# A change to a kernel

A Trainium2 kernel in raw Bass. Each change is traced through the code before it is run; then its result is given, and at the end why.

## The inputs

The reference program's inputs, by name, type and shape:

~~~text
x: float32 [64, 64, 1024]
itok_B_78_3631: int32 [64]
itok_B_0_7: int32 [64]
itok_B_2182_4065: int32 [64]
_lenS: int32 [64]
L0_cond_log_dt: float32 [64]
L0_cond_C: float32 [64, 64, 2]
L0_cond_log_A_real: float32 [64, 64]
L0_cond_A_imag: float32 [64, 64]
L0_cond_D: float32 [64]
L1_cond_W_sess: float32 [8, 64, 128]
L1_cond_b_sess: float32 [8, 128]
L1_cond_W2: float32 [128, 64]
L1_cond_b2: float32 [64]
~~~

## The kernel

This version passes the check below. Parts that the changes do not touch are left out, as marked.

~~~python
import math
from contextlib import ExitStack
import concourse.bass as bass
from concourse import mybir
F32 = mybir.dt.float32
F32R = mybir.dt.float32r
I32 = mybir.dt.int32
F16 = mybir.dt.float16
ALU = mybir.AluOpType
ACT = mybir.ActivationFunctionType
B, C, T = 64, 64, 1024
N = 64
HID, SESS = 128, 8
P = 128
HALF = T // 2
CH = T // P
DUOS = CH // 2
SPLIT = CH - 3
RAD = 32
KPAD = T + P
QUAD = 4
ROUNDS = C // QUAD
AHEAD = 2
GROUP = 8
BODIES = C // GROUP
PAIRS = C // 2
PG = GROUP // 2
STEPS = 2 * PAIRS
LEAD = 3
EARLY = C - 16
XRING = 6
DIRECT = C - 4
ZRING = 4
MAGIC = 1.5 * 2.0 ** 23
TURN = 6.283185
INV_TURN = 1.0 / (2.0 * math.pi)
LN2_HI = 0.693359375
LN2_LO = math.log(2.0) - LN2_HI
def need(eng, sem, value):
    if isinstance(value, int) and value <= 0:
        return
    eng.wait_ge(sem, value)
def build_program(nc, x, len1, sid, len2, chans, log_dt, cc, log_a, a_imag, dskip, w_sess, b_sess, w2, b2, out):
    kr = nc.dram_tensor("kr", (C, KPAD), F32, kind="Internal").ap()
    xcd = nc.dram_tensor("xcd", (B, C, T), F32, kind="Internal").ap()
    xc_rows = xcd.rearrange("b c t -> (b c) t")
    out_rows = out.rearrange("b c t -> (b c) t")
    toeplitz = bass.AP(kr.tensor, 0, [[KPAD, C], [1, P], [1, T]])
    def chunk_rows(rows, q, h, g):
        view = bass.AP(rows.tensor, 0, [[2 * T, PAIRS], [T, 2], [P, 2], [C * T, B], [2 * P, DUOS], [1, P]])
        return view[bass.ds(q, 1), h, g ^ h].rearrange("q b m t -> (q b) m t")
    ctx = ExitStack()
    with ctx:
        def sb(name, shape, dt=F32):
            return ctx.enter_context(nc.sbuf_tensor(name, shape, dt))
        def sem(name):
            return ctx.enter_context(nc.semaphore(name))
        ident = sb("ident", [P, P])
        row_t = sb("row_t", [P, T], F16)
        len1_i = sb("len1_i", [P, 1], I32)
        limit = sb("limit", [P, 2])
        sids = sb("sids", [1, B], I32)
        cols = sb("cols", [P, PAIRS, 4])
        w2_s = sb("w2_s", [HID, C])
        b2_col = sb("b2_col", [P, 1])
        ones = sb("ones", [P, P])
        duo_i = sb("duo_i", [P, DUOS, P], I32)
        chan_i = sb("chan_i", [P, 1], I32)
        chan_of = sb("chan_of", [P, 1])
        ints = sb("ints", [P, 3, B], I32)
        ints_f = sb("ints_f", [P, 3, B])
        sess_i = sb("sess_i", [SESS, 1], I32)
        sess_of = sb("sess_of", [SESS, 1])
        onehot = sb("onehot", [SESS, B])
        bs = sb("bs", [SESS, HID])
        la = sb("la", [C, N])
        ai = sb("ai", [C, N])
        ccs = sb("ccs", [C, N, 2])
        ld = sb("ld", [C, 1])
        power = sb("power", [C, 1], I32)
        tiny = sb("tiny", [C, 4])
        dt_c = sb("dt_c", [C, 1])
        small = sb("small", [C, 18, N])
        stack = sb("stack", [C, 4, P])
        zrow = sb("zrow", [C, P])
        exps_i = sb("exps_i", [P, 2, RAD], I32)
        exps = sb("exps", [P, 2, RAD])
        par = sb("par", [P, 4, C])
        phase = sb("phase", [P, 4])
        mag = sb("mag", [P, 2, C, RAD])
# ... lines 91 to 98 left out
        xin = sb("xin", [P, XRING, 2, DUOS, P])
        keep = sb("keep", [P, 2, DUOS * P], I32)
        unit = sb("unit", [P, 1])
        wf = sb("wf", [P, GROUP, T])
        wh = sb("wh", [P, 4, T], F32R)
        wl = sb("wl", [P, 4, T], F32R)
        xh = sb("xh", [P, 2, 2, CH * B], F32R)
        xl = sb("xl", [P, 2, 2, CH * B], F32R)
        xf = sb("xf", [P, 2, 2, CH * B])
        xc = sb("xc", [P, PG, T])
        hid = wf[:, 4:8].rearrange("p k (b t) -> p k b t", b=2)
        tmask = sb("tmask", [P, 2, HALF], F16)
        z = sb("z", [P, ZRING, T])
        wb = sb("wb", [P, PAIRS, HID])
        ws = sb("ws", [P, SESS, HID])
        row_i = xc[:, PG - 1, :].bitcast(I32)
        ps_t = ctx.enter_context(nc.psum_tensor("ps_t", [P, 2, 512], F32))
        ps_y = ctx.enter_context(nc.psum_tensor("ps_y", [P, 4, 512], F32))
        ps_k = ctx.enter_context(nc.psum_tensor("ps_k", [P, 2, 512], F32))
        ps_o = ps_t
        ps_row = ps_k
        ps_h = ps_y[:].rearrange("p (s b) t -> p s b t", b=2)
        in_ld = sem("in_ld")
        in_la = sem("in_la")
        in_ai = sem("in_ai")
        in_len1 = sem("in_len1")
        in_ints = sem("in_ints")
        in_sids = sem("in_sids")
# ... lines 127 to 147 left out
        k_done = sem("k_done")
        krow_done = sem("krow_done")
# ... lines 150 to 154 left out
        tables_done = sem("tables_done")
# ... lines 156 to 167 left out
        conv_done = sem("conv_done")
        y_done = sem("y_done")
        unit_done = sem("unit_done")
        d_ready = sem("d_ready")
        y_stored = [sem(f"y_stored{n}") for n in range(XRING)]
        direct_rows = [sem(f"direct_rows{n}") for n in range(2)]
        xc_loaded = [sem(f"xc_loaded{n}") for n in range(PG)]
        in_ws = sem("in_ws")
        wb_masked = sem("wb_masked")
        row_done = sem("row_done")
        mm1_done = sem("mm1_done")
        hid_done = sem("hid_done")
        mm2_done = sem("mm2_done")
        tmask_done = sem("tmask_done")
        z_done = sem("z_done")
        out_done = sem("out_done")
        last_out = sem("last_out")
        stored = [sem(f"stored{n}") for n in range(ZRING)]
        xc_pairs = xc_rows.rearrange("(q b c) t -> b c q t", b=2, c=C)
        def load_rows(queue, b, channels, done):
            queue.dma_start(xc[b * C + channels.start:b * C + channels.stop, 0:2, :], xc_pairs[b, channels, 0:2, :]
                            ).then_inc(done, 16)
        def store_part(queue, q, h, g):
            queue.dma_start(chunk_rows(xcd, q, h, g), xin[g * B:(g + 1) * B, q % XRING, h]
                            ).then_inc(y_stored[q % XRING], 16)
        def move_part(queue, c, g, n):
            h = c % 2
            to = xc[c:c + C + 1:C, n, :].rearrange("b (m v t) -> b m v t", v=2, t=P)[:, :, g ^ h, :]
            queue.dma_start(to, xin[g * B + 2 * n:g * B + 2 * n + 2, (c // 2) % XRING, h]
                            ).then_inc(direct_rows[n], 16)
        def finish_last(queue, g):
            for h in range(2):
                queue.wait_ge(y_done, C - 1 + h)
                move_part(queue, C - 2 + h, g, 0)
                if h == 0:
                    move_part(queue, C - 2 + h, g, 1)
                store_part(queue, PAIRS - 1, h, g)
                if h == 1:
                    move_part(queue, C - 2 + h, g, 1)
        def stores_of(n, pairs):
            return 64 * len(range(n, pairs, XRING))
        block = ctx.enter_context(nc.Block())
        def bodies_of(body):
            for i in range(BODIES):
                body(i)
        def blocks(w, n, odd):
            own = w[:, n, :].rearrange("p (m v t) -> p m v t", v=2, t=P)
            return own[:, :, 1, :] if odd else own[:, 1:, 0, :]
        def krows(j):
            return j if j <= AHEAD else AHEAD + (j - AHEAD) * QUAD
        def makes(i):
            return not isinstance(i, int) or i < BODIES - 1
        def pair_exists(i, k):
            return not isinstance(i, int) or PG * i + k < PAIRS
        def decays_left(i):
            return not isinstance(i, int) or i + 2 < BODIES
        MAKER = 5
        def angles(eng, own_engine, j):
            TT, TS = own_engine.tensor_tensor, own_engine.tensor_scalar
            own = par[:, 0, bass.ds(j * QUAD, QUAD)]
            need(eng, e_done, j * 1)
            TT(turns[:], own.unsqueeze(1).unsqueeze(3).to_broadcast([P, 2, QUAD, RAD]),
               exps[:].unsqueeze(2).to_broadcast([P, 2, QUAD, RAD]), ALU.mult).then_inc(maker, 1)
            eng.wait_ge(maker, j * MAKER + 1)
            TS(nearest[:, 0:2], turns[:], phase[:, 0:1], MAGIC, ALU.add, ALU.add).then_inc(maker, 1)
            TS(nearest[:, 2], turns[:, 1], phase[:, 1:2], MAGIC, ALU.add, ALU.add).then_inc(maker, 1)
        def decay_arguments(own_engine, own, done):
            own_engine.tensor_tensor(
                mag[:, :, own, :], par[:, 1, own].unsqueeze(1).unsqueeze(3).to_broadcast([P, 2, GROUP, RAD]),
                exps[:].unsqueeze(2).to_broadcast([P, 2, GROUP, RAD]), ALU.mult).then_inc(done, 1)
        @block.sync
        def _(sp):
            sp.dma_start(ld[:], log_dt.rearrange("(h a) -> h a", a=1)).then_inc(in_ld, 16)
            sp.dma_start(la[:], log_a).then_inc(in_la, 16)
            def load_w(i, k):
                if k % 2 == 0:
                    sp.wait_ge(k_stored, i * 32 + (16 * (k // 2) + 16))
                src = toeplitz[bass.ds(i * GROUP + 2 * k, 2)].rearrange("h s c -> s h c")
                sp.dma_start(wf[:, 2 * (k % PG):2 * (k % PG) + 2, :], src).then_inc(w_loaded[k % PG], 16)
            def store_kernels(j):
                sp.wait_ge(krow_done, krows(j + 1))
                sp.dma_start(kr[bass.ds(j * QUAD, QUAD), 0:T].rearrange("h (a b) -> h a b", b=RAD),
                             krow[:]).then_inc(k_stored, 16)
            def store_y(i, k):
                for h in range(2):
                    sp.wait_ge(y_done, i * GROUP + (2 * k + h + 1))
                    for g in range(2):
                        store_part(sp, i * PG + k, h, g)
            def load_first_x(k):
                for h in range(2):
                    for g in range(2):
                        sp.dma_start(xin[g * B:(g + 1) * B, k, h], chunk_rows(x, k, h, g)).then_inc(x_loaded[k], 16)
# ... lines 260 to 271 left out
            sp.wait_ge(k_stored, 16)
            sp.dma_start(wf[:, 0, :], toeplitz[0]).then_inc(w_first, 16)
            sp.dma_start(wf[:, 1, :], toeplitz[1]).then_inc(w_loaded[0], 16)
            load_w(0, 1)
            store_kernels(1)
            load_w(0, 2)
            def load_tables():
                for n, v in enumerate((len2, chans, sid)):
                    sp.dma_start(ints[:, n, :], bass.AP(v.tensor, 0, [[0, P], [1, B]])).then_inc(in_ints, 16)
                sp.dma_start(sids[:], sid.rearrange("(a b) -> a b", a=1)).then_inc(in_sids, 16)
                sp.dma_start(bs[:], b_sess).then_inc(in_late, 16)
                sp.dma_start(w2_s[:], w2).then_inc(in_late, 16)
                for b in range(2):
                    sp.dma_start(ws[b * C:(b + 1) * C], w_sess.rearrange("s c n -> c s n")).then_inc(in_ws, 16)
                sp.dma_start(b2_col[:], bass.AP(b2.tensor, 0, [[0, 2], [1, C], [1, 1]])).then_inc(in_late, 16)
            def body1(i):
                for k in range(PG):
# ... lines 289 to 296 left out
                    if isinstance(i, int) and i == BODIES - 1 and k == 1:
                        sp.wait_ge(tables_done, 1)
                        for n in range(XRING):
                            sp.wait_ge(y_stored[n], stores_of(n, EARLY // 2))
                        load_rows(sp, 0, slice(0, EARLY), early_rows)
            bodies_of(body1)
            store_y(BODIES - 1, PG - 2)
            finish_last(sp, 0)
            for n in range(XRING):
                sp.wait_ge(y_stored[n], stores_of(n, PAIRS))
            def load_pair(q):
                need(sp, out_done, 2 * (q - PG) + 2)
                sp.dma_start(xc[:, q % PG, :], xc_rows[q * P:(q + 1) * P, :]).then_inc(xc_loaded[q % PG], 16)
            def store_pair(q):
                sp.wait_ge(out_done, 2 * q + 2)
                sp.dma_start(out_rows[q * P:(q + 1) * P, :], z[:, q % ZRING, :]).then_inc(stored[q % ZRING], 16)
            for q in range(2, PG):
                load_pair(q)
            for q in range(PAIRS):
                if q + PG < PAIRS:
                    load_pair(q + PG)
                if q + 1 < PAIRS:
                    store_pair(q)
            for n in range(2):
                sp.wait_ge(out_done if n == 0 else last_out, STEPS - 1 if n == 0 else 1)
                half = slice(n * HALF, (n + 1) * HALF)
                sp.dma_start(out_rows[(PAIRS - 1) * P:PAIRS * P, half], z[:, (PAIRS - 1) % ZRING, half]
                             ).then_inc(stored[(PAIRS - 1) % ZRING], 16)
            for n in range(ZRING):
                sp.wait_ge(stored[n], 16 * (PAIRS // ZRING + (n == (PAIRS - 1) % ZRING)))
        @block.gpsimd
        def _(pool):
            nc.gpsimd.memset(dplace[:], 0.0)
            nc.gpsimd.memset(zrow[:], 0.0).then_inc(d_zero, 1)
            nc.gpsimd.memset(ones[:], 1.0).then_inc(ident_done, 1)
            pool.wait_ge(ident_done, 1)
            nc.gpsimd.affine_select(out=ident[:], in_=ones[:], compare_op=ALU.is_equal, fill=0.0, base=0,
                                    pattern=[[-1, P]], channel_multiplier=1).then_inc(ident_done, 1)
            nc.gpsimd.iota(exps_i[:, 0, :], pattern=[[-1, RAD]], base=RAD - 1, channel_multiplier=0).then_inc(iota_done, 1)
            nc.gpsimd.iota(exps_i[:, 1, :], pattern=[[-RAD, RAD]], base=RAD * (RAD - 1),
                           channel_multiplier=0).then_inc(iota_done, 1)
            nc.gpsimd.iota(duo_i[:], pattern=[[2 * P, DUOS], [1, P]], base=0, channel_multiplier=0).then_inc(iota_done, 1)
            nc.gpsimd.iota(row_i, pattern=[[1, T]], base=0, channel_multiplier=0).then_inc(iota_done, 1)
            for n in range(2):
                pool.wait_ge(iota_done, 4 + n)
                nc.gpsimd.iota(chan_i[n * C:(n + 1) * C, :], pattern=[[0, 1]], base=0,
                               channel_multiplier=1).then_inc(iota_done, 1)
            pool.wait_ge(iota_done, 6)
            nc.gpsimd.iota(sess_i[:], pattern=[[0, 1]], base=0, channel_multiplier=1).then_inc(iota_done, 1)
            pool.wait_ge(iota_done, 2)
            nc.gpsimd.tensor_copy(exps[:], exps_i[:]).then_inc(exps_done, 1)
            s = [small[:, n, :] for n in range(18)]
            c_re, c_im = ccs[:, :, 0], ccs[:, :, 1]
            pool.wait_ge(in_ai, 32)
            pool.wait_ge(abs_done, 1)
            for n, one, two in ((11, s[0], s[0]), (12, ai[:], ai[:]), (13, c_re, s[0]), (14, c_im, ai[:]),
                                (15, c_re, ai[:]), (16, c_im, s[0])):
                nc.gpsimd.tensor_tensor(s[n], one, two, ALU.mult).then_inc(coef_done, 1)
            pool.wait_ge(coef_done, 6)
            nc.gpsimd.tensor_tensor(s[11], s[11], s[12], ALU.add).then_inc(coef_done, 1)
            nc.gpsimd.tensor_tensor(s[14], s[14], s[13], ALU.subtract).then_inc(coef_done, 1)
            nc.gpsimd.tensor_tensor(s[15], s[15], s[16], ALU.add).then_inc(coef_done, 1)
            pool.wait_ge(exps_done, 1)
            pool.wait_ge(par_done, 1)
            pool.wait_ge(chain, 1)
            angles(pool, nc.gpsimd, 0)
            pool.wait_ge(in_d, 64)
            pool.wait_ge(unit_done, 1)
            nc.gpsimd.tensor_scalar(dplace[:, :, RAD - 1], dplace[:, :, RAD - 1], unit[:], None, ALU.add
                                    ).then_inc(d_ready, 1)
            pool.wait_ge(krow_done, 1)
            decay_arguments(nc.gpsimd, slice(GROUP, 2 * GROUP), mag_arg[1])
            def pick_weights(i, k):
                pair = bass.ds(i * PG + k, 1)
                for b in range(2):
                    own = slice(b * C, (b + 1) * C)
                    own_sid = pool.value_load(sids[0:1, bass.ds(i * GROUP + (2 * k + b), 1)], min_val=0, max_val=SESS - 1)
                    nc.gpsimd.tensor_tensor(wb[own, pair, :], ws[own, bass.ds(own_sid, 1), :],
                                            cols[own, pair, 2:3].to_broadcast([C, 1, HID]), ALU.mult
                                            ).then_inc(wb_masked, 1)
                    pool.wait_ge(wb_masked, i * GROUP + (2 * k + b + 1))
            def body1(i):
                for k in range(PG):
                    pool.wait_ge(y_done, i * GROUP + (2 * k + 1))
                    if k == 0 and decays_left(i):
                        decay_arguments(nc.gpsimd, bass.ds(i * GROUP + 2 * GROUP, GROUP), mag_arg[1])
                    if i == 1 and k == 0:
                        pool.wait_ge(tables_done, 1)
                        pool.wait_ge(in_sids, 16)
                        pool.wait_ge(in_ws, 32)
                    if i == BODIES - 1:
                        for n in range(2 * k, 2 * k + 2):
                            pick_weights(i - 1 + n // PG, n % PG)
                    elif i > 0:
                        pick_weights(i - 1, k)
            bodies_of(body1)
            for k in range(STEPS - 1):
                pool.wait_ge(z_done, k + 1)
                m, half = k // 2, slice((k % 2) * HALF, (k % 2 + 1) * HALF)
                nc.gpsimd.tensor_tensor(z[:, m % ZRING, half], z[:, m % ZRING, half], xc[:, m % PG, half], ALU.add
                                        ).then_inc(out_done, 1)
        @block.scalar
        def _(act):
            def load_x(i, k):
                slot = (i * PG + k) % XRING
                need(act, y_stored[slot], 64 * ((i * PG + k) // XRING))
                for h in range(2):
                    for g in range(2):
                        act.dma_start(xin[g * B:(g + 1) * B, slot, h], chunk_rows(x, i * PG + k, h, g)
                                     ).then_inc(x_loaded[slot], 16)
            act.dma_start(ai[:], a_imag).then_inc(in_ai, 16)
            act.dma_start(ccs[:], cc).then_inc(in_ai, 16)
            act.wait_ge(in_la, 16)
            nc.scalar.activation(small[:, 0, :], la[:], ACT.Exp).then_inc(abs_done, 1)
            load_x(0, 2)
            act.wait_ge(red_half, 1)
            nc.scalar.activation(small[:, 5, :], small[:, 1, :], ACT.Tanh, scale=0.5).then_inc(sin_half, 1)
            nc.scalar.activation(small[:, 6:8, :], small[:, 3:5, :], ACT.Sin, scale=TURN).then_inc(sin_half, 1)
            def waves(j):
                act.wait_ge(wave_arg, j * 2 + 1)
                nc.scalar.activation(wave[:, 0:2], wave[:, 0:2], ACT.Sin, scale=-TURN, bias=phase[:, 2:3]
                                     ).then_inc(wave_done, 1)
                act.wait_ge(wave_arg, j * 2 + 2)
                nc.scalar.activation(wave[:, 2], wave[:, 2], ACT.Sin, scale=-TURN, bias=phase[:, 3:4]
                                     ).then_inc(wave_done, 1)
            def decays(own, arg, count):
                act.wait_ge(arg, count)
                nc.scalar.activation(mag[:, :, own, :], mag[:, :, own, :], ACT.Exp).then_inc(mag_done, 1)
            def split_x(i, k):
                act.wait_ge(xt_done, i * PG + (k + 1))
                need(act, conv_done, i * GROUP + (2 * k - 2))
                nc.scalar.copy(xf[:, k % 2], ps_t[:])
                nc.scalar.copy(xh[:, k % 2], ps_t[:]).then_inc(xh_done, 1)
            decays(slice(0, GROUP), mag_arg[0], 1)
            waves(0)
# ... lines 432 to 434 left out
            def split_w(i, k):
                act.wait_ge(w_loaded[(k // 2) % PG], i * 16 + (16 * (k // GROUP) + 16))
                need(act, conv_done, i * GROUP + (k // 2 * 2 - 2))
                nc.scalar.copy(wh[:, k % 4, P:], wf[:, k % GROUP, P:]).then_inc(wh_done, 1)
            act.wait_ge(w_first, 16)
            nc.scalar.copy(blocks(wh, 0, True), blocks(wf, 0, True)).then_inc(wh_odd, 1)
            nc.scalar.copy(blocks(wh, 0, False), blocks(wf, 0, False)).then_inc(wh_done, 1)
            act.wait_ge(xt_done, 2)
            nc.scalar.copy(xf[:, 1], ps_t[:])
            split_w(0, 1)
            nc.scalar.copy(xh[:, 1], ps_t[:]).then_inc(xh_done, 1)
            def body1(i):
                for k in range(PG):
# ... lines 448 to 458 left out
                    if isinstance(i, int) and i == BODIES - 1 and k == 1:
                        act.wait_ge(tables_done, 1)
                        for n in range(XRING):
                            act.wait_ge(y_stored[n], stores_of(n, EARLY // 2))
                        load_rows(act, 1, slice(0, EARLY), early_rows)
                    if k == 2 and decays_left(i):
                        decays(bass.ds(i * GROUP + 2 * GROUP, GROUP), mag_arg[1], i + 2)
            bodies_of(body1)
            act.wait_ge(k_done, ROUNDS)
            act.wait_ge(krow_done, krows(ROUNDS))
            act.wait_ge(tables_done, 1)
            nc.scalar.copy(ps_row[:], row_t[:].rearrange("p (n t) -> p n t", n=2)).then_inc(row_done, 1)
            nc.scalar.activation(gelu_first[:], cols[:, 0, 0:1], ACT.Gelu)
            for c in range(DIRECT, C - 2):
                act.wait_ge(y_done, c + 1)
                for n in range(2):
                    for g in range(2):
                        move_part(act, c, g, n)
            for n in range(XRING):
                act.wait_ge(y_stored[n], stores_of(n, DIRECT // 2))
            for b in range(2):
                load_rows(act, b, slice(EARLY, DIRECT), late_rows)
            finish_last(act, 1)
            for k in range(STEPS):
                act.wait_ge(mm1_done, k + 1)
                need(act, mm2_done, k - 3)
                for b in range(2):
                    nc.scalar.activation(hid[:, k % 4, b, :], ps_h[:, k % 2, b, :], ACT.Gelu,
                                         bias=cols[:, k // 2, b:b + 1]).then_inc(hid_done, 1)
        @block.vector
        def _(dve):
            steps = [0]
            def link(ins):
                steps[0] += 1
                ins.then_inc(chain, 1)
                dve.wait_ge(chain, steps[0])
# ... lines 495 to 503 left out
            TT, TS, STT = nc.vector.tensor_tensor, nc.vector.tensor_scalar, nc.vector.scalar_tensor_tensor
            def reduce(j):
                dve.wait_ge(maker, j * MAKER + 2)
                STT(wave[:, 0:2], nearest[:, 0:2], MAGIC, turns[:], ALU.subtract, ALU.subtract).then_inc(wave_arg, 1)
                dve.wait_ge(maker, j * MAKER + 3)
                STT(wave[:, 2], nearest[:, 2], MAGIC, turns[:, 1], ALU.subtract, ALU.subtract).then_inc(wave_arg, 1)
            dve.wait_ge(ident_done, 2)
            nc.vector.tensor_reduce(unit[:], ident[:, RAD - 1::RAD], mybir.AxisListType.X, ALU.add).then_inc(unit_done, 1)
            whole, rem, poly = tiny[:, 0:1], tiny[:, 1:2], tiny[:, 2:3]
            dve.wait_ge(in_ld, 16)
# ... lines 514 to 569 left out
            def factors(j):
                hs = bass.ds(j * QUAD, QUAD)
                dve.wait_ge(wave_done, j * 2 + 2)
                need(dve, k_done, j * 1)
                for n in (1, 2):
                    TT(wave[:, n], wave[:, n], par[:, n + 1, hs].unsqueeze(2).to_broadcast([P, QUAD, RAD]), ALU.mult
                       ).then_inc(maker, 1)
                TT(e1[:], wave[:, 0], mag[:, 0, hs, :], ALU.mult)
                dve.wait_ge(maker, j * MAKER + 5)
                TT(wave[:, 1], wave[:, 1], wave[:, 2], ALU.add).then_inc(sum_done, 1)
                dve.wait_ge(sum_done, j + 1)
                TT(e2[:], wave[:, 1], mag[:, 1, hs, :], ALU.mult).then_inc(e_done, 1)
            def finish_kernels(j):
                dve.wait_ge(k_done, j + 1)
                need(dve, k_stored, j * 16)
                if j < AHEAD:
                    TT(krow[:], ps_k[:, 0, 0:RAD], dplace[:, j, :], ALU.add).then_inc(krow_done, 1)
                    return
                for q in range(QUAD):
                    own = slice(q * RAD, (q + 1) * RAD)
                    TT(krow[own, :], ps_k[own, 0, own], dplace[own, j, :], ALU.add).then_inc(krow_done, 1)
            def split_x(i, k):
                dve.wait_ge(xh_done, i * PG + (k + 1))
                nc.vector.tensor_tensor(xl[:, k % 2], ps_t[:], xh[:, k % 2], ALU.subtract).then_inc(xl_done, 1)
# ... lines 594 to 608 left out
            def keep_masks():
                dve.wait_ge(limit_done, 4)
                for n in range(2):
                    TS(keep[:, n], duo_i[:].rearrange("p m t -> p (m t)"), limit[:, n:n + 1], None, ALU.is_lt
                       ).then_inc(limit_done, 1)
# ... lines 614 to 627 left out
            def split_w(i, k):
                dve.wait_ge(wh_done, i * GROUP + (k + 1))
                nc.vector.tensor_tensor(wl[:, k % 4, P:], wf[:, k % GROUP, P:], wh[:, k % 4, P:],
                                        ALU.subtract).then_inc(wl_done, 1)
            def keep_y(i, k):
                nc.vector.copy_predicated(
                    xin[:, (i * PG + k // 2) % XRING, k % 2].rearrange("p m t -> p (m t)"), keep[:, k % 2],
                    ps_y[:, k % 4, ::-1]).then_inc(y_done, 1)
            def keep_pair(i, k):
                for h in range(2):
                    dve.wait_ge(conv_done, i * GROUP + (2 * k + h + 1))
                    keep_y(i, 2 * k + h)
            dve.wait_ge(wh_odd, 1)
            TT(blocks(wl, 0, True), blocks(wf, 0, True), blocks(wh, 0, True), ALU.subtract).then_inc(wl_odd, 1)
            dve.wait_ge(wh_done, 1)
            TT(blocks(wl, 0, False), blocks(wf, 0, False), blocks(wh, 0, False), ALU.subtract).then_inc(wl_done, 1)
            split_w(0, 1)
            split_x(0, 1)
            dve.wait_ge(limit_done, 6)
            def body1(i):
                for k in range(PG):
# ... lines 649 to 669 left out
                    if i == 1 and k == 2:
                        dve.wait_ge(bias_mm, 1)
                        nc.vector.tensor_copy(cols[:, :, 0:2], ps_k[:, 1, 0:B].rearrange("p (q b) -> p q b", b=2)
                                              ).then_inc(tables_done, 1)
            bodies_of(body1)
            dve.wait_ge(in_late, 48)
            dve.wait_ge(tables_done, 1)
            dve.wait_ge(row_done, 1)
            def time_mask(k):
                need(dve, z_done, k - 1)
                nc.vector.tensor_scalar(tmask[:, k % 2, :], ps_row[:, k % 2, :], cols[:, k // 2, 3:4], None, ALU.is_lt
                                        ).then_inc(tmask_done, 1)
            time_mask(0)
            for k in range(STEPS):
                m, half = (k // 2) % ZRING, slice((k % 2) * HALF, (k % 2 + 1) * HALF)
                if k + 1 < STEPS:
                    time_mask(k + 1)
                dve.wait_ge(mm2_done, k + 1)
                dve.wait_ge(tmask_done, k + 1)
                if k % 2 == 0:
                    need(dve, stored[m], 16 * (k // (2 * ZRING)))
                nc.vector.scalar_tensor_tensor(z[:, m, half], ps_o[:, k % 2, :], b2_col[:], tmask[:, k % 2, :],
                                               ALU.add, ALU.mult).then_inc(z_done, 1)
            dve.wait_ge(z_done, STEPS)
            last = (PAIRS - 1) % ZRING
            TT(z[:, last, HALF:], z[:, last, HALF:], xc[:, PG - 1, HALF:], ALU.add).then_inc(last_out, 1)
        @block.tensor
        def _(pe):
            def transpose_x(i, k):
                need(pe, xl_done, i * PG + k)
                slot = (i * PG + k) % XRING
                pe.wait_ge(x_loaded[slot], 64 * ((i * PG + k) // XRING) + 64)
                for h in range(2):
                    for m in range(DUOS):
                        to = m if h == 0 else DUOS - 1 - m
                        last = nc.tensor.transpose(ps_t[:, h, to * P:(to + 1) * P], xin[:, slot, h, m, :], ident[:])
                last.then_inc(xt_done, 1)
            def kernels(j):
                pe.wait_ge(e_done, j + 1)
                need(pe, krow_done, krows(j))
                if j >= AHEAD:
                    nc.tensor.matmul(ps_k[:, 0, 0:QUAD * RAD], e2[:].rearrange("p q a -> p (q a)"),
                                     e1[:].rearrange("p q b -> p (q b)"), start=True, stop=True).then_inc(k_done, 1)
                    return
                for q in range(QUAD):
                    last = nc.tensor.matmul(ps_k[RAD * q:RAD * (q + 1), 0, 0:RAD], e2[:, q, :], e1[:, q, :],
                                            start=True, stop=True)
                last.then_inc(k_done, 1)
            pe.wait_ge(ident_done, 2)
            for n in range(2):
                pe.wait_ge(stack_done, 2 * n + 2)
                if n == 1:
                    pe.wait_ge(par_done, 1)
                for q in (2 * n, 2 * n + 1):
                    last = nc.tensor.transpose(ps_k[:, 1, q * C:(q + 1) * C], stack[:, q, :], ident[0:C, 0:C])
                last.then_inc(par_t, 1)
                if n == 0:
                    transpose_x(0, 0)
# ... lines 728 to 731 left out
            def conv(i, k):
                xs = k % 2
                pe.wait_ge(xl_done, i * PG + (k + 1))
                need(pe, y_done, i * GROUP + (2 * k - 2))
                def lags(w, n, c, duos):
                    own = w[:, n, :].rearrange("p (m v t) -> p m v t", v=2, t=P)
                    return own[:, (c + 1) // 2:(c + 1) // 2 + duos, (c + 1) % 2, :]
                def duo_product(h, c):
                    duos = (CH - c) // 2
                    dst = ps_y[:, 2 * (k % 2) + h, 0:duos * P].rearrange("p (m t) -> p m t", t=P)
                    cols = slice(c * B, (c + 2) * B) if h == 0 else slice((CH - 2 - c) * B, (CH - c) * B)
                    if c >= SPLIT:
                        return nc.tensor.matmul(dst, xf[:, xs, h, cols], lags(wf, 2 * k + h, c, duos),
                                                start=False, stop=(c == CH - 2))
                    for t, (w, v) in enumerate(((wh, xh), (wl, xh), (wh, xl))):
                        last = nc.tensor.matmul(dst, v[:, xs, h, cols], lags(w, (2 * k + h) % 4, c, duos),
                                                start=(c == 0 and t == 0), stop=False)
                    return last
                if i + k == 0:
                    pe.wait_ge(wl_odd, 1)
                    for c in (0, 2, 4):
                        duo_product(0, c)
                pe.wait_ge(wl_done, i * GROUP + (2 * k + 1))
                for c in (1, 3) if i + k == 0 else range(SPLIT):
                    duo_product(0, c)
                if i == 0 and k == 1:
                    kernels(AHEAD)
                pe.wait_ge(wl_done, i * GROUP + (2 * k + 2))
                duo_product(1, 0)
                for h in range(2):
# ... lines 762 to 765 left out
                for c in range(SPLIT, CH - 1):
                    last = duo_product(0, c)
                last.then_inc(conv_done, 1)
                for c in range(1, CH - 1):
                    last = duo_product(1, c)
                last.then_inc(conv_done, 1)
            def body1(i):
                for k in range(PG):
                    if pair_exists(i, k + 1) and not (isinstance(i, int) and i == 0 and k == 0):
                        transpose_x(i, k + 1)
                    if k % 2 == 1 and makes(i) and i + k > 1:
                        kernels(i * 2 + (k // 2 + AHEAD))
                    conv(i, k)
                    if i == 1 and k == 1:
                        pe.wait_ge(onehot_done, 1)
                        pe.wait_ge(in_late, 48)
                        nc.tensor.matmul(ps_k[:, 1, 0:B], bs[:], onehot[:], start=True, stop=True).then_inc(bias_mm, 1)
            bodies_of(body1)
            pe.wait_ge(xl_done, PAIRS)
            for _ in range(3):
                nc.tensor.matmul(ps_o[:, 0, :], ident[:], xf[:, 0, 0, :], start=True, stop=True)
            pe.wait_ge(y_done, C)
            pe.wait_ge(wb_masked, (BODIES - 1) * GROUP)
            def hidden(k):
                q, half = k // 2, slice((k % 2) * HALF, (k % 2 + 1) * HALF)
                need(pe, hid_done, 2 * (k - 2) + 2)
                if k % 2 == 0 and q == PAIRS - PG:
                    pe.wait_ge(wb_masked, B)
                if k == 0:
                    pe.wait_ge(early_rows, 32)
                    pe.wait_ge(late_rows, 32)
                    pe.wait_ge(direct_rows[0], 128)
                elif k == 2:
                    pe.wait_ge(direct_rows[1], 128)
                elif k % 2 == 0 and q > 1:
                    pe.wait_ge(xc_loaded[q % PG], 16 * (q // PG + (q % PG > 1)))
                for b in range(2):
                    own = slice(b * C, (b + 1) * C)
                    last = nc.tensor.matmul(ps_h[:, k % 2, b, :], wb[own, q, :], xc[own, q % PG, half],
                                            start=True, stop=True)
                last.then_inc(mm1_done, 1)
            def outputs(k):
                pe.wait_ge(hid_done, 2 * k + 2)
                need(pe, z_done, k - 1)
                for b in range(2):
                    last = nc.tensor.matmul(ps_o[b * C:(b + 1) * C, k % 2, :], w2_s[:], hid[:, k % 4, b, :],
                                            start=True, stop=True)
                last.then_inc(mm2_done, 1)
            for k in range(2):
                hidden(k)
            for q in range(PAIRS):
                if q + 1 < PAIRS:
                    for k in range(2 * q + 2, 2 * q + 4):
                        hidden(k)
                for k in range(2 * q, 2 * q + 2):
                    outputs(k)
_INS = ["x", "itok_B_78_3631", "itok_B_0_7", "itok_B_2182_4065", "_lenS", "L0_cond_log_dt", "L0_cond_C",
        "L0_cond_log_A_real", "L0_cond_A_imag", "L0_cond_D", "L1_cond_W_sess", "L1_cond_b_sess", "L1_cond_W2",
        "L1_cond_b2"]
def kernel(**inputs):
    import numpy as np
    import concourse.bacc as bacc
# ... lines 828 to 830 left out
    for name in _INS:
        a = np.ascontiguousarray(inputs[name])
        arrays[f"in_{name}"] = a
        args.append(nc.dram_tensor(f"in_{name}", a.shape, mybir.dt.from_np(a.dtype), kind="ExternalInput").ap())
    args.append(nc.dram_tensor("out_0", (B, C, T), F32, kind="ExternalOutput").ap())
# ... lines 836 to 840 left out
~~~

## The check

Each version is built for the chip and then run in the instruction-level simulator with its race detector on. The run must end, and the outputs must be finite and agree with the reference within bounds. A version can fail by a data race, a semaphore race, a deadlock, NaN or inf, wrong values, a read of memory that it has not written, or a refusal by the build. The simulator fills memory that was never written with NaN and refuses most reads of bytes that still belong to an earlier tile.

## Change 1, to the kernel above

~~~diff
--- before.py
+++ after.py
@@ -1,4 +1,5 @@
 import math
+from collections import namedtuple
 from contextlib import ExitStack
 import concourse.bass as bass
 from concourse import mybir
@@ -6,6 +7,7 @@
 F32R = mybir.dt.float32r
 I32 = mybir.dt.int32
 F16 = mybir.dt.float16
+U8 = mybir.dt.uint8
 ALU = mybir.AluOpType
 ACT = mybir.ActivationFunctionType
 B, C, T = 64, 64, 1024
@@ -25,12 +27,14 @@
 BODIES = C // GROUP
 PAIRS = C // 2
 PG = GROUP // 2
-STEPS = 2 * PAIRS
 LEAD = 3
 EARLY = C - 16
 XRING = 6
 DIRECT = C - 4
 ZRING = 4
+UNIT = 256
+FIVE = 5
+CRING = 2 * PG
 MAGIC = 1.5 * 2.0 ** 23
 TURN = 6.283185
 INV_TURN = 1.0 / (2.0 * math.pi)
@@ -64,7 +68,6 @@
         w2_s = sb("w2_s", [HID, C])
         b2_col = sb("b2_col", [P, 1])
         ones = sb("ones", [P, P])
-        duo_i = sb("duo_i", [P, DUOS, P], I32)
         chan_i = sb("chan_i", [P, 1], I32)
         chan_of = sb("chan_of", [P, 1])
         ints = sb("ints", [P, 3, B], I32)
@@ -73,15 +76,10 @@
         sess_of = sb("sess_of", [SESS, 1])
         onehot = sb("onehot", [SESS, B])
         bs = sb("bs", [SESS, HID])
-        la = sb("la", [C, N])
-        ai = sb("ai", [C, N])
-        ccs = sb("ccs", [C, N, 2])
         ld = sb("ld", [C, 1])
         power = sb("power", [C, 1], I32)
         tiny = sb("tiny", [C, 4])
         dt_c = sb("dt_c", [C, 1])
-        small = sb("small", [C, 18, N])
-        stack = sb("stack", [C, 4, P])
         zrow = sb("zrow", [C, P])
         exps_i = sb("exps_i", [P, 2, RAD], I32)
         exps = sb("exps", [P, 2, RAD])
@@ -104,20 +102,71 @@
         wl = sb("wl", [P, 4, T], F32R)
         xh = sb("xh", [P, 2, 2, CH * B], F32R)
         xl = sb("xl", [P, 2, 2, CH * B], F32R)
+        early_w = wf[:, 4:6].rearrange("p k t -> p (k t)")
+        small = early_w[0:C, 0:18 * N].rearrange("c (k n) -> c k n", n=N)
+        stack = early_w[0:C, 18 * N:18 * N + 4 * P].rearrange("c (q p) -> c q p", q=4)
+        la, ai = (early_w[0:C, 18 * N + 4 * P + n * N:18 * N + 4 * P + (n + 1) * N] for n in range(2))
+        ccs = early_w[0:C, 20 * N + 4 * P:22 * N + 4 * P].rearrange("c (n v) -> c n v", v=2)
         xf = sb("xf", [P, 2, 2, CH * B])
         xc = sb("xc", [P, PG, T])
-        hid = wf[:, 4:8].rearrange("p k (b t) -> p k b t", b=2)
-        tmask = sb("tmask", [P, 2, HALF], F16)
-        z = sb("z", [P, ZRING, T])
+        hid = wf[:, 3:8].rearrange("p k t -> p (k t)").rearrange("p (g b t) -> p g b t", g=2, b=2)
+        z = xin[:, XRING - ZRING:].rearrange("p s h m t -> p s (h m t)")
+        tmask = sb("tmask", [P, PAIRS, T], U8)
         wb = sb("wb", [P, PAIRS, HID])
         ws = sb("ws", [P, SESS, HID])
         row_i = xc[:, PG - 1, :].bitcast(I32)
+        duo_i = xc[:, PG - 2, 0:DUOS * P].bitcast(I32).rearrange("p (m t) -> p m t", m=DUOS)
         ps_t = ctx.enter_context(nc.psum_tensor("ps_t", [P, 2, 512], F32))
         ps_y = ctx.enter_context(nc.psum_tensor("ps_y", [P, 4, 512], F32))
         ps_k = ctx.enter_context(nc.psum_tensor("ps_k", [P, 2, 512], F32))
-        ps_o = ps_t
-        ps_row = ps_k
-        ps_h = ps_y[:].rearrange("p (s b) t -> p s b t", b=2)
+        def xc_of(q):
+            n = q % CRING
+            return xc[:, n, :] if n < PG else wl[:, n - PG, :].bitcast(F32)
+        early = [(q, n) for q in range(2) for n in range(4)]
+        units = early + [(q, n) for q in range(2, PAIRS) for n in range(4)]
+        counts = [4] + [FIVE] * ((len(units) - 8) // FIVE) + [4]
+        assert sum(counts) == len(units)
+        Piece = namedtuple("Piece", "q start width group slot at")
+        def pieces_of_groups():
+            made, first = [], 0
+            for g, count in enumerate(counts):
+                runs = []
+                for n, (q, u) in enumerate(units[first:first + count]):
+                    joins = runs and runs[-1] == (q, u - 1, 1) and not (g == len(counts) - 1 and n == count - 1)
+                    if joins:
+                        runs[-1] = (q, u - 1, 2)
+                    else:
+                        runs.append((q, u, 1))
+                first += count
+                free, at = [0, 1], 0
+                own = []
+                for q, u, wide in runs:
+                    slot = free.pop(0) if wide == 2 or 2 in [m.slot for m in own] else 2
+                    own.append(Piece(q, u * UNIT, wide * UNIT, g, slot, at))
+                    at += wide * UNIT
+                made += sorted(own, key=lambda p: p.slot != 2)
+            return made
+        pieces = pieces_of_groups()
+        COUNT = len(pieces)
+        def ends_of(q):
+            return 1 + max(n for n, p in enumerate(pieces) if p.q == q)
+        def before_in_slot(n):
+            return max((m + 1 for m in range(n) if pieces[m].slot == pieces[n].slot), default=0)
+        def before_group(g):
+            return sum(p.group < g for p in pieces)
+        def columns(n):
+            return slice(pieces[n].start, pieces[n].start + pieces[n].width)
+        def hid_bank(n, b):
+            p = pieces[n]
+            if p.slot < 2:
+                return ps_y[:, 2 * p.slot + b, 0:p.width]
+            return ps_k[:, b, b * UNIT:(b + 1) * UNIT]
+        def out_bank(n):
+            p = pieces[n]
+            return ps_t[:, p.slot, 0:p.width] if p.slot < 2 else ps_k[:, 1, 0:UNIT]
+        def hid_of(n, b):
+            p = pieces[n]
+            return hid[:, p.group % 2, b, p.at:p.at + p.width]
         in_ld = sem("in_ld")
         in_la = sem("in_la")
         in_ai = sem("in_ai")
@@ -171,10 +220,9 @@
         d_ready = sem("d_ready")
         y_stored = [sem(f"y_stored{n}") for n in range(XRING)]
         direct_rows = [sem(f"direct_rows{n}") for n in range(2)]
-        xc_loaded = [sem(f"xc_loaded{n}") for n in range(PG)]
+        xc_loaded = [sem(f"xc_loaded{n}") for n in range(CRING)]
         in_ws = sem("in_ws")
         wb_masked = sem("wb_masked")
-        row_done = sem("row_done")
         mm1_done = sem("mm1_done")
         hid_done = sem("hid_done")
         mm2_done = sem("mm2_done")
@@ -305,25 +353,28 @@
             for n in range(XRING):
                 sp.wait_ge(y_stored[n], stores_of(n, PAIRS))
             def load_pair(q):
-                need(sp, out_done, 2 * (q - PG) + 2)
-                sp.dma_start(xc[:, q % PG, :], xc_rows[q * P:(q + 1) * P, :]).then_inc(xc_loaded[q % PG], 16)
+                if q >= CRING:
+                    sp.wait_ge(out_done, ends_of(q - CRING))
+                sp.dma_start(xc_of(q), xc_rows[q * P:(q + 1) * P, :]).then_inc(xc_loaded[q % CRING], 16)
             def store_pair(q):
-                sp.wait_ge(out_done, 2 * q + 2)
+                sp.wait_ge(out_done, ends_of(q))
                 sp.dma_start(out_rows[q * P:(q + 1) * P, :], z[:, q % ZRING, :]).then_inc(stored[q % ZRING], 16)
-            for q in range(2, PG):
+            sp.wait_ge(conv_done, C)
+            for q in range(2, CRING):
                 load_pair(q)
             for q in range(PAIRS):
-                if q + PG < PAIRS:
-                    load_pair(q + PG)
+                if q + CRING < PAIRS:
+                    load_pair(q + CRING)
                 if q + 1 < PAIRS:
                     store_pair(q)
-            for n in range(2):
-                sp.wait_ge(out_done if n == 0 else last_out, STEPS - 1 if n == 0 else 1)
-                half = slice(n * HALF, (n + 1) * HALF)
-                sp.dma_start(out_rows[(PAIRS - 1) * P:PAIRS * P, half], z[:, (PAIRS - 1) % ZRING, half]
-                             ).then_inc(stored[(PAIRS - 1) % ZRING], 16)
+            last = (PAIRS - 1) % ZRING
+            own = [n for n in range(COUNT) if pieces[n].q == PAIRS - 1]
+            for n in own:
+                sp.wait_ge(last_out if n == COUNT - 1 else out_done, 1 if n == COUNT - 1 else n + 1)
+                sp.dma_start(out_rows[(PAIRS - 1) * P:PAIRS * P, columns(n)], z[:, last, columns(n)]
+                             ).then_inc(stored[last], 16)
             for n in range(ZRING):
-                sp.wait_ge(stored[n], 16 * (PAIRS // ZRING + (n == (PAIRS - 1) % ZRING)))
+                sp.wait_ge(stored[n], 16 * (PAIRS // ZRING + (len(own) - 1) * (n == last)))
         @block.gpsimd
         def _(pool):
             nc.gpsimd.memset(dplace[:], 0.0)
@@ -366,6 +417,8 @@
                                     ).then_inc(d_ready, 1)
             pool.wait_ge(krow_done, 1)
             decay_arguments(nc.gpsimd, slice(GROUP, 2 * GROUP), mag_arg[1])
+            def time_mask(q):
+                nc.gpsimd.tensor_scalar(tmask[:, q, :], row_t[:], cols[:, q, 3:4], None, ALU.is_lt).then_inc(tmask_done, 1)
             def pick_weights(i, k):
                 pair = bass.ds(i * PG + k, 1)
                 for b in range(2):
@@ -387,13 +440,15 @@
                     if i == BODIES - 1:
                         for n in range(2 * k, 2 * k + 2):
                             pick_weights(i - 1 + n // PG, n % PG)
+                            time_mask(PG * (i - 1) + n)
                     elif i > 0:
                         pick_weights(i - 1, k)
+                        time_mask(PG * (i - 1) + k)
             bodies_of(body1)
-            for k in range(STEPS - 1):
-                pool.wait_ge(z_done, k + 1)
-                m, half = k // 2, slice((k % 2) * HALF, (k % 2 + 1) * HALF)
-                nc.gpsimd.tensor_tensor(z[:, m % ZRING, half], z[:, m % ZRING, half], xc[:, m % PG, half], ALU.add
+            for n in range(COUNT - 1):
+                pool.wait_ge(z_done, n + 1)
+                q, own = pieces[n].q, columns(n)
+                nc.gpsimd.tensor_tensor(z[:, q % ZRING, own], z[:, q % ZRING, own], xc_of(q)[:, own], ALU.add
                                         ).then_inc(out_done, 1)
         @block.scalar
         def _(act):
@@ -464,10 +519,7 @@
                     if k == 2 and decays_left(i):
                         decays(bass.ds(i * GROUP + 2 * GROUP, GROUP), mag_arg[1], i + 2)
             bodies_of(body1)
-            act.wait_ge(k_done, ROUNDS)
-            act.wait_ge(krow_done, krows(ROUNDS))
             act.wait_ge(tables_done, 1)
-            nc.scalar.copy(ps_row[:], row_t[:].rearrange("p (n t) -> p n t", n=2)).then_inc(row_done, 1)
             nc.scalar.activation(gelu_first[:], cols[:, 0, 0:1], ACT.Gelu)
             for c in range(DIRECT, C - 2):
                 act.wait_ge(y_done, c + 1)
@@ -479,12 +531,12 @@
             for b in range(2):
                 load_rows(act, b, slice(EARLY, DIRECT), late_rows)
             finish_last(act, 1)
-            for k in range(STEPS):
-                act.wait_ge(mm1_done, k + 1)
-                need(act, mm2_done, k - 3)
+            for n in range(COUNT):
+                act.wait_ge(mm1_done, n + 1)
+                need(act, mm2_done, before_group(pieces[n].group - 1))
                 for b in range(2):
-                    nc.scalar.activation(hid[:, k % 4, b, :], ps_h[:, k % 2, b, :], ACT.Gelu,
-                                         bias=cols[:, k // 2, b:b + 1]).then_inc(hid_done, 1)
+                    nc.scalar.activation(hid_of(n, b), hid_bank(n, b), ACT.Gelu, bias=cols[:, pieces[n].q, b:b + 1]
+                                         ).then_inc(hid_done, 1)
         @block.vector
         def _(dve):
             steps = [0]
@@ -674,25 +726,18 @@
             bodies_of(body1)
             dve.wait_ge(in_late, 48)
             dve.wait_ge(tables_done, 1)
-            dve.wait_ge(row_done, 1)
-            def time_mask(k):
-                need(dve, z_done, k - 1)
-                nc.vector.tensor_scalar(tmask[:, k % 2, :], ps_row[:, k % 2, :], cols[:, k // 2, 3:4], None, ALU.is_lt
-                                        ).then_inc(tmask_done, 1)
-            time_mask(0)
-            for k in range(STEPS):
-                m, half = (k // 2) % ZRING, slice((k % 2) * HALF, (k % 2 + 1) * HALF)
-                if k + 1 < STEPS:
-                    time_mask(k + 1)
-                dve.wait_ge(mm2_done, k + 1)
-                dve.wait_ge(tmask_done, k + 1)
-                if k % 2 == 0:
-                    need(dve, stored[m], 16 * (k // (2 * ZRING)))
-                nc.vector.scalar_tensor_tensor(z[:, m, half], ps_o[:, k % 2, :], b2_col[:], tmask[:, k % 2, :],
+            for n in range(XRING - ZRING, XRING):
+                dve.wait_ge(y_stored[n], stores_of(n, PAIRS))
+            for n in range(COUNT):
+                q, own = pieces[n].q, columns(n)
+                dve.wait_ge(mm2_done, n + 1)
+                dve.wait_ge(tmask_done, q + 1)
+                need(dve, stored[q % ZRING], 16 * (q // ZRING))
+                nc.vector.scalar_tensor_tensor(z[:, q % ZRING, own], out_bank(n), b2_col[:], tmask[:, q, own],
                                                ALU.add, ALU.mult).then_inc(z_done, 1)
-            dve.wait_ge(z_done, STEPS)
-            last = (PAIRS - 1) % ZRING
-            TT(z[:, last, HALF:], z[:, last, HALF:], xc[:, PG - 1, HALF:], ALU.add).then_inc(last_out, 1)
+            dve.wait_ge(z_done, COUNT)
+            q, own = pieces[COUNT - 1].q, columns(COUNT - 1)
+            TT(z[:, q % ZRING, own], z[:, q % ZRING, own], xc_of(q)[:, own], ALU.add).then_inc(last_out, 1)
         @block.tensor
         def _(pe):
             def transpose_x(i, k):
@@ -783,42 +828,48 @@
             bodies_of(body1)
             pe.wait_ge(xl_done, PAIRS)
             for _ in range(3):
-                nc.tensor.matmul(ps_o[:, 0, :], ident[:], xf[:, 0, 0, :], start=True, stop=True)
+                nc.tensor.matmul(ps_t[:, 0, :], ident[:], xf[:, 0, 0, :], start=True, stop=True)
             pe.wait_ge(y_done, C)
             pe.wait_ge(wb_masked, (BODIES - 1) * GROUP)
-            def hidden(k):
-                q, half = k // 2, slice((k % 2) * HALF, (k % 2 + 1) * HALF)
-                need(pe, hid_done, 2 * (k - 2) + 2)
-                if k % 2 == 0 and q == PAIRS - PG:
+            pe.wait_ge(krow_done, krows(ROUNDS))
+            pe.wait_ge(tables_done, 1)
+            def hidden(n):
+                q, own = pieces[n].q, columns(n)
+                need(pe, hid_done, 2 * before_in_slot(n))
+                if pieces[n].slot == 2:
+                    need(pe, z_done, max((m + 1 for m in range(COUNT) if pieces[m].group < pieces[n].group - 1
+                                          and pieces[m].slot == 2), default=0))
+                if q == PAIRS - PG:
                     pe.wait_ge(wb_masked, B)
-                if k == 0:
+                if n == 0:
                     pe.wait_ge(early_rows, 32)
                     pe.wait_ge(late_rows, 32)
-                    pe.wait_ge(direct_rows[0], 128)
-                elif k == 2:
-                    pe.wait_ge(direct_rows[1], 128)
-                elif k % 2 == 0 and q > 1:
-                    pe.wait_ge(xc_loaded[q % PG], 16 * (q // PG + (q % PG > 1)))
+                if q < 2:
+                    pe.wait_ge(direct_rows[q], 128)
+                else:
+                    pe.wait_ge(xc_loaded[q % CRING], 16 * (q // CRING + (q % CRING > 1)))
                 for b in range(2):
-                    own = slice(b * C, (b + 1) * C)
-                    last = nc.tensor.matmul(ps_h[:, k % 2, b, :], wb[own, q, :], xc[own, q % PG, half],
-                                            start=True, stop=True)
+                    rows = slice(b * C, (b + 1) * C)
+                    last = nc.tensor.matmul(hid_bank(n, b), wb[rows, q, :], xc_of(q)[rows, own], start=True, stop=True)
                 last.then_inc(mm1_done, 1)
-            def outputs(k):
-                pe.wait_ge(hid_done, 2 * k + 2)
-                need(pe, z_done, k - 1)
+            def outputs(n):
+                pe.wait_ge(hid_done, 2 * n + 2)
+                need(pe, z_done, before_in_slot(n))
+                if pieces[n].slot == 2:
+                    need(pe, hid_done, 2 * max((m + 1 for m in range(COUNT) if pieces[m].group == pieces[n].group + 1
+                                                and pieces[m].slot == 2), default=0))
                 for b in range(2):
-                    last = nc.tensor.matmul(ps_o[b * C:(b + 1) * C, k % 2, :], w2_s[:], hid[:, k % 4, b, :],
-                                            start=True, stop=True)
+                    last = nc.tensor.matmul(out_bank(n)[b * C:(b + 1) * C], w2_s[:], hid_of(n, b), start=True, stop=True)
                 last.then_inc(mm2_done, 1)
-            for k in range(2):
-                hidden(k)
-            for q in range(PAIRS):
-                if q + 1 < PAIRS:
-                    for k in range(2 * q + 2, 2 * q + 4):
-                        hidden(k)
-                for k in range(2 * q, 2 * q + 2):
-                    outputs(k)
+            groups = [[n for n in range(COUNT) if pieces[n].group == g] for g in range(len(counts))]
+            for n in groups[0]:
+                hidden(n)
+            for g, group in enumerate(groups):
+                if g + 1 < len(groups):
+                    for n in groups[g + 1]:
+                        hidden(n)
+                for n in group:
+                    outputs(n)
 _INS = ["x", "itok_B_78_3631", "itok_B_0_7", "itok_B_2182_4065", "_lenS", "L0_cond_log_dt", "L0_cond_C",
         "L0_cond_log_A_real", "L0_cond_A_imag", "L0_cond_D", "L1_cond_W_sess", "L1_cond_b_sess", "L1_cond_W2",
         "L1_cond_b2"]
~~~

### Trace

1. The diff, in order.
- Imports and constants: `namedtuple`, `U8`, `UNIT`, `FIVE`, `CRING` = 8; `STEPS` goes.
- `duo_i`, `la`, `ai`, `ccs`, `small`, `stack` stop being tensors. `duo_i` becomes a view of `xc[:, 2]`, the others views of `wf[:, 4:6]`.
- `hid` becomes `wf[:, 3:8]`, `z` becomes `xin[:, 2:6]`, `tmask` becomes U8 [P, 32, 1024].
- `xc_of` adds four `wl` slots; pieces, groups and bank functions are new, slot 2 living in `ps_k`; `xc_loaded` has 8 entries, `row_done` goes.
- SP: loads, stores and last stores count by piece; a `conv_done` wait is added.
- Pool: masks are made there. ACT: the row copy and its waits go. DVE: masks go, `y_stored` waits come. PE: hidden and outputs run by group.

2. Early views. `small` takes elements 0..1151, `stack` 1152..1663, `la` 1664..1727, `ai` 1728..1791, `ccs` 1792..1919, all below 2048 and disjoint. The next writer of `wf[:, 4:6]` is `load_w(0, 2)`, which waits `k_stored` at 0 + 16 + 16 = 32. That needs `store_kernels(1)`, hence `krow_done` 2, hence `k_done`, `e_done`, and `par` made from the transposed `stack`. Pool's products go into `stack` through `coef_done`, ACT's through `sin_half`. Part of the setup is left out, but every printed reader lies behind that chain.

3. `duo_i` is 512 words of `xc[:, 2]`, written by the iota and read by `keep_masks`. The next writer is `load_pair(2)`, after every `y_stored` and `conv_done` C. The masks come before `y_done` on the DVE, so the reads are over. `row_i` sits in `xc[:, 3]`, as before the change.

4. Space. Added: tmask 32768 - 2048 = 30720 bytes. Removed: z 16384, small 4608, stack 2048, duo_i 2048, la and ai 512, ccs 512, in all 26112. Growth is 4608 bytes. The printed tensors come to about 208 KiB afterwards, and the names missing from the declarations (turns, nearest, wave, e1, e2, krow, dplace, gelu_first) about 7 KiB more by their uses, so about 215 KiB. The Trainium skill's SBUF page gives 224 KiB active and about 208 usable after a 16 KiB descriptor scratch. The earlier version, by the same sum near 211 KiB, already exceeds 208 and builds, so the full scratch is not what limits this build. The remaining margin is about 8 KiB against 224; the exact limit is not printed.

5. `z` over `xin` slots 2..5. Who still reads these? `move_part` handles c = 60..63, pairs 30 and 31, slots 0 and 1. The last pairs of slots 2..5 are 26..29. The DVE waits `y_stored[n]` at `stores_of(n, PAIRS)`, 64*5 = 320 for each of slots 2..5, so all stores have been read out. No overlap remains.

6. Pieces. `counts` is 4, 24 times 5, 4: 128 units.
- Group 0: q0 [0:512] slot 0, [512:1024] slot 1, n = 0, 1.
- Group 1: (2,0) slot 2 sorted first, n = 2, then (1,0) and (1,2) in slots 0 and 1.
- Group 2: (2,3) slot 2, (2,1) slot 0, (3,0) slot 1. Groups 3 and 4 likewise hold one single and two doubles, and the pattern repeats every 20 units.
- Group 25: (31,2) slot 2, (31,0) slot 0, (31,3) slot 1, unjoined by the last-unit rule.

COUNT is 2 + 72 + 3 = 77. `hid` offers 5120 = 2*2*1280 elements; a group's largest end is 1280. It fits.

7. `xc` ring. The first `wl` writes are q = 4..7, after SP's `conv_done` 64, the last conv matmul, itself behind the DVE's `wl_done`. Load 8 waits `ends_of(0)` = 2 on `out_done`; Pool has then read slot 0, and the PE earlier still. PE waits: q = 2 for 16, q = 8 for 16*(1+0) = 16, q = 10 for 32, matching the loads. q = 2 at n = 2 precedes q = 1, but load 2 needs nothing from the tail.

8. Store ring. q = 4 needs `stored[0]` 16, from store 0, which needs `out_done` 2. SP issues load 8, store 0, load 9, store 1; each needs only `ends_of` the same q. Even where q = 7 leads q = 6 in group 5, store 3 needs only group 3. No cycle. The last pair gives n = 74, 75, 76 with `out_done` 75, 76 and `last_out`; Pool makes exactly 76. `stored[3]` ends at 7 + 3 = 10 = 8 + 2 stores.

9. Is `ps_k` bank 1 shared safely? It holds hidden b=1 in columns 256..511 and outputs in 0..255. The PSUM page forbids two engines on one bank and quadrant at once, even at disjoint columns. For group g: H(g+1) is written after `z_done` of slot-2 pieces in groups below g, so the DVE has read O(g-1). O(g) waits `hid_done` for H(g+1), so ACT has read it. H(g+2) waits `z_done` for O(g). Every pair of accesses alternates. At group 24, O waits H(25); at group 25 the extra wait vanishes, and its own `hid_done` covers ACT's read. `start=True` clears bits over the bank, but each product is a single matmul, so nothing accumulates.

10. Do these waits cycle? Before H(g+1) the PE has issued outputs(g-1), so the DVE can supply `z_done`. For H(g+1), ACT needs `mm2_done` `before_group(g)`, outputs through g-1, already issued; then O(g) proceeds. That also protects the two `hid` halves. The slot-0 and slot-1 banks are covered by `before_in_slot`.

11. Row tiles: hidden b=0 and b=1 start at partitions 0 and 64 and write different banks, slot 2 included (banks 0 and 1). Outputs contract over 128 rows.

12. Entry to the tail. `krow_done` krows(16) = 2 + 14*4 = 58 frees `ps_k` bank 0; `tables_done` frees bank 1; `y_done` 64 frees `ps_y`; `xl_done` frees `ps_t`. The waits ACT lost are replaced here. The hidden banks' first ACT writes into `wf[:, 3:8]` follow `mm1_done`, and matmuls complete in program order.

13. Pool masks. SBUF only: `row_t`, `cols`, U8 output, no PSUM. Indices run 0..23 for i = 1..6, then 24..31. Pool waits `tables_done` at i = 1, before the first. The DVE waits `tmask_done` q + 1. The writers of `row_t` and `cols[:, :, 3]` are left out; the old ACT copy of `row_t` was likewise issued behind `tables_done`. Values up to 1023 are exact in F16, and 0/1 in U8 multiplies correctly.

14. `wb_masked` 64 is first demanded in group 22, (28,0), before q = 29 appears in group 23. Closed.

15. Weighing: the riskiest new access is the output half of `ps_k` bank 1, closed by the added `hid_done` and `z_done` waits for slot 2. The residue is unprinted setup order and the space limit. A pass is forecast.

Verdict before the run: it passes the check (chance of passing: 82 in 100).

### Result

The version passed the check. It also gave the right result on a Trainium2 chip.

## Why change 1 passed

A near version failed with a data race:

~~~text
PsumBankConflict: PSUM bank conflict (core 0): Activation READ(ps_k) and the earlier PE WRITE(ps_k) both use PSUM bank 7, partitions 0-31, and nothing orders them: the earlier instruction is PE instruction #1464 and engine Activation is only synchronized with PE instructions through #1457.
Prior Instruction I-5649 :  PE Matmult wait:S[hid_done]>=10 out=[dt.float32@ps_k_set+512:[[1024, 64], [1, 256]]] in=[dt.float32@wf_set+6656:[[8192, 128], [1, 256]], dt.float32@w2_s_set:[[64, 128], [1, 64]]] start_tensor_calc=True stop_tensor_calc=True tile_size=(128, 64) tile_position=(0, 0) 
[cut]
~~~

From that version to this one:

~~~diff
--- before.py
+++ after.py
@@ -140,8 +140,10 @@
                 first += count
                 free, at = [0, 1], 0
+                own = []
                 for q, u, wide in runs:
-                    slot = free.pop(0) if wide == 2 or 2 in [m.slot for m in made if m.group == g] else 2
-                    made.append(Piece(q, u * UNIT, wide * UNIT, g, slot, at))
+                    slot = free.pop(0) if wide == 2 or 2 in [m.slot for m in own] else 2
+                    own.append(Piece(q, u * UNIT, wide * UNIT, g, slot, at))
                     at += wide * UNIT
+                made += sorted(own, key=lambda p: p.slot != 2)
             return made
         pieces = pieces_of_groups()
@@ -835,4 +837,7 @@
                 q, own = pieces[n].q, columns(n)
                 need(pe, hid_done, 2 * before_in_slot(n))
+                if pieces[n].slot == 2:
+                    need(pe, z_done, max((m + 1 for m in range(COUNT) if pieces[m].group < pieces[n].group - 1
+                                          and pieces[m].slot == 2), default=0))
                 if q == PAIRS - PG:
                     pe.wait_ge(wb_masked, B)
@@ -851,4 +856,7 @@
                 pe.wait_ge(hid_done, 2 * n + 2)
                 need(pe, z_done, before_in_slot(n))
+                if pieces[n].slot == 2:
+                    need(pe, hid_done, 2 * max((m + 1 for m in range(COUNT) if pieces[m].group == pieces[n].group + 1
+                                                and pieces[m].slot == 2), default=0))
                 for b in range(2):
                     last = nc.tensor.matmul(out_bank(n)[b * C:(b + 1) * C], w2_s[:], hid_of(n, b), start=True, stop=True)
~~~

The tightest spot is the `ps_k` bank that slot 2 uses twice. For b=1, `hid_bank` returns columns 256..511 of `ps_k[:, 1]`; `out_bank` returns columns 0..255 of the same bank. The Trainium skill's PSUM page gives the deciding rule: two engines may not be on one bank and quadrant at once, disjoint columns included.

The PE issues hidden of group g+1 before outputs of group g, so ACT may still be reading H(g+1) when outputs(g) writes. In `outputs`, `need(pe, hid_done, 2 * max(...` over slot-2 pieces of group g+1 holds that write until ACT has finished.

The near version lacked it. Its message names a PE write at `ps_k_set+512` with 256 columns, waiting only `hid_done` >= 10. That is `2 * n + 2` at n = 4; the hid offset 6656 - 3072 = 3584 = 2560 + 1024 places it in group 1. The unordered ACT read is likely that of group 2's slot-2 piece.

The added `z_done` wait in `hidden` covers the other pairing: H(g+2) being written while the DVE reads O(g). No run shows that half failing alone (not run).

The simulator and the chip run both pass this version.

The trace in hindsight. The forecast was right. Step 9 decided it: it put hidden b=1 and the outputs in one bank and closed both pairings with the added `hid_done` and `z_done` waits; step 10 showed that those waits do not cycle. The near version's message confirms the first pairing.

Recounted: COUNT 77, growth 4608 bytes, `krows(16)` 58, `stored[3]` 10.

Step 2 on who fills `stack`, and step 13 on the writers of `row_t` and `cols[:, :, 3]`, rested on left-out lines. Step 4 left the exact space limit open; the build settles that it fits.

To carry over. When a change puts two products in different columns of one PSUM bank, list every pair of engines that touch the bank, in issue order across groups, and find a wait for each pair.
